# A change to a kernel

A Trainium2 kernel in Tile for eight cores. Each change is traced through the code before it is run; then its result is given, and at the end why.

## The inputs

From the reference program:

~~~python
kernel_name = 'mk_adj_resnorm_d2_adj_r2_ba421a'
~~~

The reference program's inputs, by name, type and shape, before any split over the cores:

~~~text
x: bfloat16 [4096, 256]
adj: bfloat16 [4096, 4096]
L0_gnn_W: bfloat16 [256, 256]
L0_gnn_b: bfloat16 [256]
L1_gnn_W: bfloat16 [256, 256]
~~~

## The kernel

This version passes the check below.

~~~python
import math
from concourse import mybir
import concourse.bass as bass
from concourse.libnrt import PhysicalAddress, get_dma_mask_from_physical, logical_to_physical_core_id
from concourse.masks import make_identity
BF = mybir.dt.bfloat16
F32 = mybir.dt.float32
ALU = mybir.AluOpType
ACTF = mybir.ActivationFunctionType
AX = mybir.AxisListType.X
P = 128
GROUPS = [list(range(8))]
LN_EPS = 1e-5
CLIP = 1.0 - 1e-7
ARTANH_CAP = 8.317766166719343
ATANH_STEP = 2.0 * ARTANH_CAP - math.log(2.0) - 5.0 * math.log(10.0)
def input_shard_spec():
    return {"adj": (("core_a", "core_b", "hbm"), None)}
def kernel(tc, ins, outs):
    nc = tc.nc
    adj, x = ins["adj"], ins["x"]
    w0, b0, w1 = ins["L0_gnn_W"], ins["L0_gnn_b"], ins["L1_gnn_W"]
    out = outs[0]
    V, A, G, T, S = nc.vector, nc.scalar, nc.gpsimd, nc.tensor, nc.sync
    with tc.sbuf_pool(name="sb", bufs=1) as sb, tc.psum_pool(name="ps", bufs=1) as ps:
        A.preload_act_table_set("natural_log_exp_and_others")
        def st(shape, dt, name):
            return sb.tile(shape, dt, name=name)
        def pt(tag, shape, dt, bufs):
            return ps.tile(shape, dt, name=tag, tag=tag, bufs=bufs)
        ident = st([P, P], BF, "ident")
        make_identity(nc, ident[:])
        identf = st([P, P], F32, "identf")
        V.tensor_copy(identf[:], ident[:])
        sel = st([32, 4], F32, "sel")
        V.reduce_sum(out=sel[:], in_=identf[0:32, 0:32].rearrange("p (r j) -> p j r", j=4), axis=AX)
        def const(v, name):
            t_ = st([P, 1], F32, name)
            G.memset(t_[:], v)
            return t_
        one, tiny, small, ln8 = const(1.0, "one"), const(6e-20, "tiny"), const(1e-18, "small"), const(math.log(8.0), "ln8")
        xk = [st([P, 4, 256], BF, f"xk{r}") for r in range(8)]
        AB = [st([P, 4, 512], BF, f"AB{r}") for r in range(8)]
        degp = st([P, 8, 4], F32, "degp")
        w0s, w1s = st([P, 2, 256], BF, "w0s"), st([P, 2, 256], BF, "w1s")
        brow = st([1, 256], BF, "brow")
        xo = st([P, 4, 512], BF, "xo")
        pid = G.partition_id()
        def lx(r, q):
            q.dma_start(out=xk[r][:], in_=x[r * 512:(r + 1) * 512, :].rearrange("(c p) f -> p c f", p=P))
        ATq = [st([P, n, 512], BF, f"AT{q}") for q, n in enumerate((4, 4, 8, 8, 4, 4))]
        AT = [ATq[q][:, 4 * o:4 * o + 4, :] for q, o in ((0, 0), (1, 0), (2, 0), (2, 1), (3, 0), (3, 1), (4, 0), (5, 0))]
        nat = [st([P, 4, 512], BF, f"nat{q}") for q in range(2)]
        def load_t(q, r):
            S.dma_start_transpose(out=ATq[q][:], in_=adj[:, r * 512:r * 512 + ATq[q].shape[1] * P])
        def load_n(q, r):
            S.dma_start(out=nat[q][:], in_=adj[:, r * 512:(r + 1) * 512].rearrange("(i p) k -> p i k", p=P))
        with tc.manual_schedule(engines={mybir.EngineType.SP}):
            lx(0, S)
            load_n(0, 0)
            load_n(1, 7)
            A.dma_start(out=w1s[:], in_=w1[:, :].rearrange("(c p) f -> p c f", p=P))
            A.dma_start(out=w0s[:], in_=w0[:, :].rearrange("(c p) f -> p c f", p=P))
            A.dma_start(out=brow[:], in_=b0[:].rearrange("(o f) -> o f", o=1))
            lx(7, A)
            load_t(1, 1)
            lx(1, A)
            G.dma_start(out=xo[:, :, 0:256], in_=x[bass.ds(pid * 512, 512), :].rearrange("(c p) f -> p c f", p=P))
            load_t(2, 2)
            lx(2, S)
            load_t(3, 4)
            load_t(4, 6)
            for r in range(3, 7):
                lx(r, S)
        on = st([P, P], BF, "on")
        V.memset(on[:], 1.0 / 256.0)
        wz = st([P, 256], BF, "wz")
        V.memset(wz[:], 0.5)
        first = st([P, P], BF, "first")
        V.memset(first[:], 0.0)
        V.memset(first[:, 0:1], 1.0)
        w1c = st([P, 2, 256], BF, "w1c")
        ww = st([P, 2, 512], BF, "ww")
        bb = st([P, 512], BF, "bb")
        V.memset(bb[:], 0.0)
        def prep_w1():
            cm = pt("tp", [P, 512], F32, 1)
            for c in range(2):
                T.matmul(cm[:, 0:256], on[:], w1s[:, c, :], start=(c == 0), stop=(c == 1))
            for c in range(2):
                V.tensor_tensor(out=w1c[:, c, :], in0=w1s[:, c, :], in1=cm[:, 0:256], op=ALU.subtract)
        def prep_w0():
            w0t_ps = pt("tp", [P, 4, 256], BF, 1)
            for g in range(2):
                for f in range(2):
                    T.transpose(w0t_ps[:, g, f * P:(f + 1) * P], w0s[:, f, g * P:(g + 1) * P], ident[:])
            w0t = st([P, 2, 256], BF, "w0t")
            A.copy(w0t[:], w0t_ps[:, 0:2, :])
            V.tensor_copy(ww[:, :, 0:256], w0s[:])
            bc = pt("tp", [P, 2], F32, 1)
            for g in range(2):
                T.matmul(bc[:, g:g + 1], brow[0:1, g * P:(g + 1) * P], ident[0:1, 0:1], start=True, stop=True)
            bcol = st([P, 2], BF, "bcol")
            A.copy(bcol[:], bc[:])
            V.tensor_copy(bb[0:1, 0:256], brow[:])
            for f in range(2):
                m = pt("ym", [P, 512], F32, 2)
                for g in range(2):
                    T.matmul(m[:, 0:256], w0t[:, g, f * P:(f + 1) * P], w1c[:, g, :], start=(g == 0), stop=(g == 1))
                A.copy(ww[:, f, 256:512], m[:, 0:256])
            m = pt("ym", [P, 512], F32, 2)
            for g in range(2):
                T.matmul(m[0:1, 0:256], bcol[:, g:g + 1], w1c[:, g, :], start=(g == 0), stop=(g == 1))
            A.copy(bb[0:1, 256:512], m[0:1, 0:256])
        def prep_x():
            xt = st([P, 2, 512], BF, "xt")
            xt_ps = pt("tp", [P, 2, 512], BF, 1)
            for g in range(2):
                for t in range(4):
                    T.transpose(xt_ps[:, g, t * P:(t + 1) * P], xo[:, t, g * P:(g + 1) * P], ident[:])
            A.copy(xt[:], xt_ps[:])
            for h in range(2):
                m = pt("ym", [P, 2, 256], F32, 2)
                for i in range(2):
                    for g in range(2):
                        t = 2 * h + i
                        T.matmul(m[:, i, :], xt[:, g, t * P:(t + 1) * P], w1c[:, g, :], start=(g == 0), stop=(g == 1))
                A.copy(xo[:, 2 * h:2 * h + 2, 256:512], m[:])
        dsend, drecv = st([32, P], F32, "dsend"), st([32, P], F32, "drecv")
        pay = [st([P, 258], BF, f"pay{t}") for t in range(4)]
        every = [st([P, 8, 258], BF, f"every{t}") for t in range(4)]
        res = [st([P, 2, 256], BF, f"res{h}") for h in range(2)]
        allres = [st([P, 8, 2, 256], BF, f"allres{h}") for h in range(2)]
        for t in range(4):
            G.memset(pay[t][:, 257:258], 1.0)
        V.memset(allres[0][:], 0.0)
        G.memset(allres[1][:], 0.0)
        with tc.collective(replica_groups=GROUPS, shared_outs=[t_[:] for t_ in [drecv] + every + allres], sems=9) as cc:
            z = [[pt("acc", [P, 512], F32, 4) for _ in range(2)] for _ in range(2)]
            rsum = pt("rs", [P, 512], F32, 1)
            nz, ns = [0, 0], [0]
            def binarize(src, dst, acc):
                V.tensor_scalar(out=dst, in0=src, scalar1=0.0, scalar2=None, op0=ALU.not_equal, op1=ALU.add, accum_out=acc)
            def binz(r):
                for j in range(4):
                    binarize(AT[r][:, j, :], AB[r][:, j, :], degp[:, r, j:j + 1])
            def zz(r, hs):
                for j in range(4):
                    for h in hs:
                        for g in range(2):
                            T.matmul(z[h][g][:, 0:256], xk[r][:, j, g * P:(g + 1) * P], AB[r][:, j, h * 256:(h + 1) * 256], start=(nz[h] == 0), stop=(nz[h] == 31))
                        nz[h] += 1
            def rows(r):
                for j in range(4):
                    T.matmul(rsum[:], first[:], AB[r][:, j, :], start=(ns[0] == 0), stop=(ns[0] == 31))
                    ns[0] += 1
            def flip(q):
                for c in range(2):
                    tp = pt("ym", [P, 2, 512], BF, 2)
                    for j in range(2):
                        for i in range(4):
                            T.transpose(tp[:, j, i * P:(i + 1) * P], nat[q][:, i, (2 * c + j) * P:(2 * c + j + 1) * P], ident[:])
                    for j in range(2):
                        binarize(tp[:, j, :], AB[7 * q][:, 2 * c + j, :], degp[:, 7 * q, 2 * c + j:2 * c + j + 1])
                    A.copy(AT[7 * q][:, 2 * c:2 * c + 2, :], tp[:])
            def warm(lhs, rhs, n):
                tp = pt("tp", [P, 256], F32, 1)
                for _ in range(n):
                    T.matmul(tp[:], lhs, rhs, start=True, stop=True)
            both = (0, 1)
            with tc.manual_schedule(engines={mybir.EngineType.DVE, mybir.EngineType.Activation, mybir.EngineType.PE}):
                warm(on[:], wz[:], 16)
                prep_w1()
                flip(0)
                rows(0)
                zz(0, both)
                flip(1)
                rows(7)
                prep_w0()
                zz(7, both)
                binz(1)
                rows(1)
                zz(1, both)
                prep_x()
                warm(AB[1][:, 3, 0:P], xk[0][:, 0, 0:256], 10)
                for r in range(2, 7):
                    binz(r)
                rows(2)
                rows(3)
                zz(2, both)
                rows(4)
                rows(5)
                rows(6)
                d_ps = pt("tp", [32, P], F32, 1)
                T.matmul(d_ps[:], degp[:].rearrange("p r j -> p (r j)"), identf[:], start=True, stop=True)
                V.tensor_copy(dsend[:], d_ps[:])
                rsrow = st([P, 512], BF, "rsrow")
                A.copy(rsrow[:], rsum[:])
                for r in range(3, 7):
                    zz(r, (0,))
            cc.remote_dma_broadcast_einops(drecv[:], dsend[:], remote_sem=cc.sems[0], rearrange="R (S j) p -> S (R j) p")
            cc.wait_inc(cc.sems[0], 16, acquire=[drecv[:]])
            dg, d2e = st([P, 4], F32, "deg"), st([P, 4], F32, "d2e")
            dd = [st([P, P], BF, f"dd{t}") for t in range(4)]
            def degrees():
                dp = pt("tp", [P, 4], F32, 1)
                T.matmul(dp[:], drecv[:], sel[:], start=True, stop=True)
                V.tensor_copy(dg[:], dp[:])
                for t in range(2):
                    V.tensor_scalar(out=dd[t][:], in0=ident[:], scalar1=dg[:, t:t + 1], scalar2=None, op0=ALU.mult)
                V.scalar_tensor_tensor(out=d2e[:], in0=dg[:], scalar=LN_EPS, in1=dg[:], op0=ALU.mult, op1=ALU.mult)
            c0 = st([P, 4], F32, "c0")
            x1 = [st([P, 256], F32, f"x1_{t}") for t in range(4)]
            floor = math.log(1e-20 / 256.0)
            def layer0(h):
                s2 = lambda name, *k: st([P, *(k or (2,))], F32, f"{name}{h}")
                ts = (2 * h, 2 * h + 1)
                zt = st([P, 2, 256], BF, f"zt{h}")
                A.copy(zt[:, 0, :], z[h][0][:, 0:256])
                V.tensor_copy(zt[:, 1, :], z[h][1][:, 0:256])
                tags = (("ym", 2),) * 2 + (("acc", 4),) * 2 if h == 0 else (("acc", 4),) * 2 + (("tp", 1), ("rs", 1))
                ym = [[pt(tags[2 * i + c][0], [P, 256], F32, tags[2 * i + c][1]) for c in range(2)] for i in range(2)]
                for i, t in enumerate(ts):
                    for c in (1, 0):
                        T.matmul(ym[i][c][:], rsrow[:, t * P:(t + 1) * P], bb[:, c * 256:(c + 1) * 256], start=True, stop=False)
                        for g in range(2):
                            T.matmul(ym[i][c][:], zt[:, g, i * P:(i + 1) * P], ww[:, g, c * 256:(c + 1) * 256], start=False, stop=False)
                if h == 0:
                    degrees()
                for i, t in enumerate(ts):
                    for c in (1, 0):
                        T.matmul(ym[i][c][:], dd[t][:], xo[:, t, c * 256:(c + 1) * 256], start=False, stop=True)
                yield
                mv, pk = s2("mv", 2, 2), s2("pk", 3, 2)
                for i in range(2):
                    bs = s2(f"bs{i}_", 6)
                    V.bn_stats(bs[:], ym[i][0][:])
                    junk = sb.tile([P, 256], BF, name="junk", tag="junk", bufs=2)
                    A.activation(junk[:], ym[i][1][:], ACTF.Square, scale=1.0 / 16.0, accum_out=pk[:, 0, i:i + 1])
                    V.bn_aggr(mv[:, i, :], bs[:])
                V.tensor_tensor(out=pk[:, 2, :], in0=mv[:, :, 1], in1=d2e[:, 2 * h:2 * h + 2], op=ALU.add)
                V.tensor_scalar(out=pk[:, 1, :], in0=mv[:, :, 1], scalar1=1e-24, scalar2=None, op0=ALU.max)
                V.tensor_scalar(out=pk[:, 0, :], in0=pk[:, 0, :], scalar1=1e-24, scalar2=None, op0=ALU.max)
                yield
                L = s2("L", 3, 2)
                A.activation(L[:], pk[:], ACTF.Ln, scale=2.0 ** 20)
                V.scalar_tensor_tensor(out=L[:, 0:2, :], in0=L[:, 2:3, :].to_broadcast([P, 2, 2]), scalar=floor, in1=L[:, 0:2, :], op0=ALU.add, op1=ALU.max)
                D = s2("D", 2, 2)
                V.tensor_tensor(out=D[:], in0=L[:, 0:2, :], in1=L[:, 1:3, :], op=ALU.subtract)
                ex = s2("ex", 2, 2)
                A.activation(ex[:], D[:], ACTF.Exp, scale=0.5)
                iq, ms, rs = s2("iq"), s2("ms"), s2("rs")
                G.tensor_tensor(out=ms[:], in0=L[:, 0, :], in1=L[:, 2, :], op=ALU.subtract)
                A.activation(iq[:], L[:, 0, :], ACTF.Exp, scale=-0.5)
                G.tensor_scalar(out=ms[:], in0=ms[:], scalar1=floor + 1e-5, scalar2=32.0, op0=ALU.is_gt, op1=ALU.mult)
                G.tensor_tensor(out=iq[:], in0=iq[:], in1=ms[:], op=ALU.mult)
                yield
                yv, lp, lm, u2 = s2("yv"), s2("lp"), s2("lm"), s2("u2")
                V.tensor_scalar(out=yv[:], in0=ex[:, 1, :], scalar1=16.0, scalar2=CLIP, op0=ALU.mult, op1=ALU.min)
                A.activation(lp[:], yv[:], ACTF.Ln, bias=one[:])
                A.activation(lm[:], yv[:], ACTF.Ln, scale=-1.0, bias=one[:])
                V.tensor_tensor(out=u2[:], in0=lp[:], in1=lm[:], op=ALU.subtract)
                V.tensor_tensor(out=u2[:], in0=u2[:], in1=ex[:, 0, :], op=ALU.mult)
                yield
                ee, ei, sh, ch = s2("ee"), s2("ei"), s2("sh"), s2("ch")
                A.activation(ee[:], u2[:], ACTF.Exp)
                A.activation(ei[:], u2[:], ACTF.Exp, scale=-1.0)
                A.activation(rs[:], L[:, 2, :], ACTF.Exp, scale=-0.5)
                V.tensor_tensor(out=sh[:], in0=ee[:], in1=ei[:], op=ALU.subtract)
                G.tensor_tensor(out=ch[:], in0=ee[:], in1=ei[:], op=ALU.add)
                V.tensor_tensor(out=sh[:], in0=sh[:], in1=iq[:], op=ALU.mult)
                for i, t in enumerate(ts):
                    G.tensor_scalar(out=pay[t][:, 256:257], in0=ch[:, i:i + 1], scalar1=0.5, scalar2=1e-15 - 1.0, op0=ALU.mult, op1=ALU.max)
                A.activation(pay[ts[0]][:, 0:256], ym[0][1][:], ACTF.Copy, scale=sh[:, 0:1])
                V.tensor_scalar(out=pay[ts[1]][:, 0:256], in0=ym[1][1][:], scalar1=sh[:, 1:2], scalar2=None, op0=ALU.mult)
                for t in ts:
                    cc.remote_dma_broadcast_einops(every[t][:], pay[t][:], remote_sem=cc.sems[1 + t], repeat="R p f -> S p R f")
                yield
                V.tensor_scalar(out=rs[:], in0=rs[:], scalar1=1024.0, scalar2=None, op0=ALU.mult)
                for i, t in enumerate(ts):
                    V.tensor_scalar(out=x1[t][:], in0=ym[i][0][:], scalar1=mv[:, i, 0:1], scalar2=rs[:, i:i + 1], op0=ALU.subtract, op1=ALU.mult)
                G.tensor_tensor(out=c0[:, 2 * h:2 * h + 2], in0=ex[:, 1, :], in1=ex[:, 1, :], op=ALU.mult)
                G.tensor_scalar(out=c0[:, 2 * h:2 * h + 2], in0=c0[:, 2 * h:2 * h + 2], scalar1=LN_EPS, scalar2=None, op0=ALU.add)
            with tc.manual_schedule(engines={mybir.EngineType.DVE, mybir.EngineType.Activation, mybir.EngineType.PE}):
                c_0, c_1 = layer0(0), layer0(1)
                next(c_0)
                for r in range(3, 7):
                    zz(r, (1,))
                next(c_0)
                for t in range(2, 4):
                    V.tensor_scalar(out=dd[t][:], in0=ident[:], scalar1=dg[:, t:t + 1], scalar2=None, op0=ALU.mult)
                next(c_0)
                next(c_0)
                next(c_0)
                next(c_1)
                next(c_0, None)
                for _ in c_1:
                    pass
            w = [pt(("acc", "ym")[t // 2], [P, 512], F32, (4, 2)[t // 2]) for t in range(4)]
            nw = [0] * 4
            def wmm(t, j, r):
                T.matmul(w[t][:, 0:258], AT[r][:, j, t * P:(t + 1) * P], every[j][:, r, :], start=(nw[t] == 0), stop=(nw[t] == 31))
                nw[t] += 1
            def chunk(t, js):
                for j in js:
                    for r in range(8):
                        wmm(t, j, r)
            LS = {}
            def layer1_tile(t):
                h, i = divmod(t, 2)
                if i == 0:
                    for k, sh in dict(da=(2, 2), sg=(2, 2), sgn=(2,), ssn=(2,), rm=(2, 2), c1=(2,)).items():
                        LS[k] = st([P, *sh], F32, f"{k}_{h}")
                L_, n = LS, w[t][:, 0:256]
                r_ = LS[f"r{t}"] = st([P, 256], F32, f"r_{t}")
                V.tensor_copy(L_["da"][:, :, i], w[t][:, 256:258])
                V.tensor_scalar(out=L_["sg"][:, :, i], in0=L_["da"][:, :, i], scalar1=0.0, scalar2=0.5, op0=ALU.is_ge, op1=ALU.subtract)
                V.tensor_tensor(out=L_["sgn"][:, i:i + 1], in0=L_["sg"][:, 0, i:i + 1], in1=L_["sg"][:, 1, i:i + 1], op=ALU.mult)
                junk = sb.tile([P, 256], BF, name="junk", tag="junk", bufs=2)
                A.activation(junk[:], n, ACTF.Square, accum_out=L_["ssn"][:, i:i + 1])
                A.activation(r_[:], n, ACTF.Relu, scale=L_["sgn"][:, i:i + 1])
            def layer1_stats(t):
                h, i = divmod(t, 2)
                bs = st([P, 6], F32, f"bs_{t}")
                V.bn_stats(bs[:], LS[f"r{t}"][:])
                junk3 = sb.tile([P, 256], BF, name="junk3", tag="junk3", bufs=2)
                V.scalar_tensor_tensor(out=junk3[:], in0=LS[f"r{t}"][:], scalar=1.0 / 128.0, in1=x1[t][:], op0=ALU.mult, op1=ALU.mult, accum_out=LS["c1"][:, i:i + 1])
                V.bn_aggr(LS["rm"][:, i, :], bs[:])
            def layer1_pair(h):
                s2 = lambda name, k=1: st([P, 2] if k == 1 else [P, k, 2], F32, f"{name}_{h}")
                ts = (2 * h, 2 * h + 1)
                da, sg, ssn, rm, c1 = (LS[k] for k in ("da", "sg", "ssn", "rm", "c1"))
                rd, ah, tq, om, cl, nh = s2("rd"), s2("ah"), s2("tq"), s2("om", 2), s2("cl"), s2("nh")
                V.tensor_tensor(out=rd[:], in0=da[:, 0, :], in1=da[:, 0, :], op=ALU.mult)
                V.tensor_tensor(out=ah[:], in0=da[:, 1, :], in1=sg[:, 1, :], op=ALU.mult)
                V.tensor_scalar(out=rd[:], in0=rd[:], scalar1=1e-20, scalar2=None, op0=ALU.max)
                V.reciprocal(rd[:], rd[:])
                lt, lo_, th = s2("lt", 3), s2("lo"), s2("th", 3)
                V.tensor_tensor(out=tq[:], in0=ssn[:], in1=rd[:], op=ALU.mult)
                A.activation(lt[:, 0, :], tq[:], ACTF.Ln, bias=tiny[:])
                V.tensor_scalar(out=om[:, 0, :], in0=tq[:], scalar1=-1.0, scalar2=1.0, op0=ALU.mult, op1=ALU.add)
                A.activation(lt[:, 1, :], lt[:, 0, :], ACTF.Exp, scale=0.5)
                V.tensor_scalar(out=om[:, 1, :], in0=om[:, 0, :], scalar1=1e-10, scalar2=None, op0=ALU.max)
                A.activation(lo_[:], om[:, 1, :], ACTF.Ln)
                V.tensor_scalar(out=cl[:], in0=om[:, 0, :], scalar1=-2e-5, scalar2=ATANH_STEP, op0=ALU.is_lt, op1=ALU.mult)
                A.activation(lt[:, 2, :], lt[:, 1, :], ACTF.Ln, bias=one[:])
                layer1_stats(ts[1])
                yield
                V.scalar_tensor_tensor(out=nh[:], in0=lo_[:], scalar=-0.5, in1=cl[:], op0=ALU.mult, op1=ALU.add)
                V.tensor_tensor(out=th[:, 0, :], in0=lt[:, 2, :], in1=nh[:], op=ALU.add)
                m2, lss, dl, rho, ip = s2("m2"), s2("lss", 2), s2("dl"), s2("rho"), s2("ip", 2)
                V.tensor_tensor(out=m2[:], in0=rm[:, :, 0], in1=rm[:, :, 0], op=ALU.mult)
                V.scalar_tensor_tensor(out=th[:, 1, :], in0=th[:, 0, :], scalar=2.0 * ARTANH_CAP, in1=ah[:], op0=ALU.min, op1=ALU.mult)
                V.tensor_tensor(out=m2[:], in0=m2[:], in1=rm[:, :, 1], op=ALU.add)
                A.activation(lss[:, 0, :], ssn[:], ACTF.Ln, bias=small[:])
                A.activation(lss[:, 1, :], m2[:], ACTF.Ln, scale=256.0, bias=small[:])
                V.tensor_tensor(out=dl[:], in0=lss[:, 1, :], in1=lss[:, 0, :], op=ALU.subtract)
                A.activation(rho[:], dl[:], ACTF.Exp, scale=0.5, bias=ln8[:])
                A.activation(ip[:, 0, :], lss[:, 1, :], ACTF.Exp, scale=-0.5)
                V.scalar_tensor_tensor(out=th[:, 2, :], in0=th[:, 1, :], scalar=ARTANH_CAP, in1=rho[:], op0=ALU.min, op1=ALU.mult)
                e, g = s2("e", 3), s2("g")
                A.activation(e[:, 0, :], th[:, 2, :], ACTF.Exp)
                V.tensor_scalar(out=ip[:, 1, :], in0=ip[:, 0, :], scalar1=-2.0, scalar2=None, op0=ALU.mult)
                V.tensor_scalar(out=e[:, 1, :], in0=e[:, 0, :], scalar1=1.0, scalar2=None, op0=ALU.add)
                V.reciprocal(e[:, 2, :], e[:, 1, :])
                V.scalar_tensor_tensor(out=g[:], in0=e[:, 2, :], scalar=-0.5, in1=ip[:, 1, :], op0=ALU.add, op1=ALU.mult)
                yield
                vr, mn = s2("vr", 3), s2("mn")
                for i, t in enumerate(ts):
                    V.tensor_scalar(out=vr[:, 0, i:i + 1], in0=g[:, i:i + 1], scalar1=rm[:, i, 1:2], scalar2=c1[:, i:i + 1], op0=ALU.mult, op1=ALU.add)
                    A.activation(vr[:, 1, i:i + 1], vr[:, 0, i:i + 1], ACTF.Ln, scale=g[:, i:i + 1], bias=c0[:, t:t + 1])
                A.activation(vr[:, 2, :], vr[:, 1, :], ACTF.Exp, scale=-0.5)
                x2 = [st([P, 256], F32, f"x2_{t}") for t in ts]
                V.tensor_tensor(out=mn[:], in0=g[:], in1=rm[:, :, 0], op=ALU.mult)
                for i, t in enumerate(ts):
                    V.scalar_tensor_tensor(out=x2[i][:], in0=LS[f"r{t}"][:], scalar=g[:, i:i + 1], in1=x1[t][:], op0=ALU.mult, op1=ALU.add)
                for i, t in enumerate(ts):
                    V.tensor_scalar(out=res[h][:, i, :], in0=x2[i][:], scalar1=mn[:, i:i + 1], scalar2=vr[:, 2, i:i + 1], op0=ALU.subtract, op1=ALU.mult)
            def deliver(t):
                for arm in tc.SwitchCoreId([mybir.EngineType.Pool], n=128):
                    rank = arm.logical % 8
                    if rank == 0:
                        total = 0
                        for k in range(1, 8):
                            src = logical_to_physical_core_id(arm.logical + k, arm.node_id_4, trn_type="TRN2")
                            total += get_dma_mask_from_physical(src, int(arm) % 128).bit_count()
                        cc.wait_inc(cc.sems[5 + t], total, acquire=[allres[t][:]])
                    else:
                        dst = logical_to_physical_core_id(arm.logical - rank, arm.node_id_4, trn_type="TRN2")
                        to = PhysicalAddress.from_phys(dst, node_id=arm.node_id_4)
                        cc.remote_dma(allres[t][:, rank, :, :], res[t][:], remote_sem=cc.sems[5 + t], pid=to.pnc, routing_id=to.rid,
                                      dma_engine_mask=get_dma_mask_from_physical(int(arm) % 128, dst))
                rows = out[:, :].rearrange("(r h i p) f -> h p r i f", r=8, h=2, p=P)[t]
                S.dma_start(out=rows[:, 0, :, :], in_=res[t][:])
                for i in range(2):
                    S.dma_start(out=rows[:, 1:8, i, :], in_=allres[t][:, 1:8, i, :])
            for j in range(4):
                cc.wait_inc(cc.sems[1 + j], 16, acquire=[every[j][:]])
            lo, hi = (0, 1), (2, 3)
            chunk(0, lo)
            chunk(1, lo)
            chunk(2, lo)
            chunk(0, hi)
            chunk(1, hi)
            chunk(2, hi)
            chunk(3, lo + hi)
            with tc.manual_schedule(engines={mybir.EngineType.DVE, mybir.EngineType.Activation}):
                layer1_tile(0)
                layer1_stats(0)
                layer1_tile(1)
                p_0, p_1 = layer1_pair(0), layer1_pair(1)
                next(p_0)
                layer1_tile(2)
                next(p_0)
                next(p_0, None)
                layer1_stats(2)
                layer1_tile(3)
                for _ in p_1:
                    pass
            deliver(0)
            deliver(1)
~~~

## The check

Each version is built for the chip and then run in the instruction-level simulator with its race detector on. The run must end, and the outputs must be finite and agree with the reference within bounds. A version can fail by a data race, a semaphore race, a deadlock, NaN or inf, wrong values, a read of memory that it has not written, or a refusal by the build. The simulator fills memory that was never written with NaN and refuses most reads of bytes that still belong to an earlier tile. Tile gives a tile its slot at its first write; tiles of one tag take their slots in the order in which the code first writes them, while other ready work may be reordered; a deadlock over slots is found when the kernel is built.

## Change 1, to the kernel above

~~~diff
--- before.py
+++ after.py
@@ -1,3 +1,4 @@
+import heapq
 import math
 from concourse import mybir
 import concourse.bass as bass
@@ -89,20 +90,21 @@
                 T.matmul(cm[:, 0:256], on[:], w1s[:, c, :], start=(c == 0), stop=(c == 1))
             for c in range(2):
                 V.tensor_tensor(out=w1c[:, c, :], in0=w1s[:, c, :], in1=cm[:, 0:256], op=ALU.subtract)
-        def prep_w0():
+        w0t = st([P, 2, 256], BF, "w0t")
+        def prep_w0a():
             w0t_ps = pt("tp", [P, 4, 256], BF, 1)
             for g in range(2):
                 for f in range(2):
                     T.transpose(w0t_ps[:, g, f * P:(f + 1) * P], w0s[:, f, g * P:(g + 1) * P], ident[:])
-            w0t = st([P, 2, 256], BF, "w0t")
             A.copy(w0t[:], w0t_ps[:, 0:2, :])
             V.tensor_copy(ww[:, :, 0:256], w0s[:])
+            V.tensor_copy(bb[0:1, 0:256], brow[:])
+        def prep_w0b():
             bc = pt("tp", [P, 2], F32, 1)
             for g in range(2):
                 T.matmul(bc[:, g:g + 1], brow[0:1, g * P:(g + 1) * P], ident[0:1, 0:1], start=True, stop=True)
             bcol = st([P, 2], BF, "bcol")
             A.copy(bcol[:], bc[:])
-            V.tensor_copy(bb[0:1, 0:256], brow[:])
             for f in range(2):
                 m = pt("ym", [P, 512], F32, 2)
                 for g in range(2):
@@ -112,13 +114,14 @@
             for g in range(2):
                 T.matmul(m[0:1, 0:256], bcol[:, g:g + 1], w1c[:, g, :], start=(g == 0), stop=(g == 1))
             A.copy(bb[0:1, 256:512], m[0:1, 0:256])
-        def prep_x():
-            xt = st([P, 2, 512], BF, "xt")
+        xt = st([P, 2, 512], BF, "xt")
+        def prep_xa():
             xt_ps = pt("tp", [P, 2, 512], BF, 1)
             for g in range(2):
                 for t in range(4):
                     T.transpose(xt_ps[:, g, t * P:(t + 1) * P], xo[:, t, g * P:(g + 1) * P], ident[:])
             A.copy(xt[:], xt_ps[:])
+        def prep_xb():
             for h in range(2):
                 m = pt("ym", [P, 2, 256], F32, 2)
                 for i in range(2):
@@ -129,13 +132,15 @@
         dsend, drecv = st([32, P], F32, "dsend"), st([32, P], F32, "drecv")
         pay = [st([P, 258], BF, f"pay{t}") for t in range(4)]
         every = [st([P, 8, 258], BF, f"every{t}") for t in range(4)]
-        res = [st([P, 2, 256], BF, f"res{h}") for h in range(2)]
-        allres = [st([P, 8, 2, 256], BF, f"allres{h}") for h in range(2)]
+        groups = ((0, 1), (2,), (3,))
+        res = [st([P, len(ts), 256], BF, f"res{q}") for q, ts in enumerate(groups)]
+        allres = [st([P, 8, len(ts), 256], BF, f"allres{q}") for q, ts in enumerate(groups)]
         for t in range(4):
             G.memset(pay[t][:, 257:258], 1.0)
         V.memset(allres[0][:], 0.0)
-        G.memset(allres[1][:], 0.0)
-        with tc.collective(replica_groups=GROUPS, shared_outs=[t_[:] for t_ in [drecv] + every + allres], sems=9) as cc:
+        for q in range(1, 3):
+            G.memset(allres[q][:], 0.0)
+        with tc.collective(replica_groups=GROUPS, shared_outs=[t_[:] for t_ in [drecv] + every + allres], sems=8) as cc:
             z = [[pt("acc", [P, 512], F32, 4) for _ in range(2)] for _ in range(2)]
             rsum = pt("rs", [P, 512], F32, 1)
             nz, ns = [0, 0], [0]
@@ -150,10 +155,18 @@
                         for g in range(2):
                             T.matmul(z[h][g][:, 0:256], xk[r][:, j, g * P:(g + 1) * P], AB[r][:, j, h * 256:(h + 1) * 256], start=(nz[h] == 0), stop=(nz[h] == 31))
                         nz[h] += 1
+            def rowmm(rhs):
+                T.matmul(rsum[:], first[:], rhs, start=(ns[0] == 0), stop=(ns[0] == 16))
+                ns[0] += 1
+            f1 = {}
+            def fold(r):
+                f2 = sb.tile([P, 2, 512], BF, name="f2", tag="f2", bufs=2)
+                V.tensor_tensor(out=f2[:], in0=AB[r][:, 0:2, :], in1=AB[r][:, 2:4, :], op=ALU.add)
+                f1[r] = st([P, 512], BF, f"f1_{r}")
+                V.tensor_tensor(out=f1[r][:], in0=f2[:, 0, :], in1=f2[:, 1, :], op=ALU.add)
             def rows(r):
                 for j in range(4):
-                    T.matmul(rsum[:], first[:], AB[r][:, j, :], start=(ns[0] == 0), stop=(ns[0] == 31))
-                    ns[0] += 1
+                    rowmm(AB[r][:, j, :])
             def flip(q):
                 for c in range(2):
                     tp = pt("ym", [P, 2, 512], BF, 2)
@@ -172,32 +185,44 @@
                 warm(on[:], wz[:], 16)
                 prep_w1()
                 flip(0)
-                rows(0)
+                fold(0)
                 zz(0, both)
+                prep_w0a()
                 flip(1)
-                rows(7)
-                prep_w0()
+                prep_w0b()
+                rowmm(f1[0][:])
                 zz(7, both)
+                fold(7)
                 binz(1)
-                rows(1)
+                prep_xa()
+                rowmm(f1[7][:])
                 zz(1, both)
-                prep_x()
-                warm(AB[1][:, 3, 0:P], xk[0][:, 0, 0:256], 10)
-                for r in range(2, 7):
-                    binz(r)
-                rows(2)
+                fold(1)
+                prep_xb()
+                rowmm(f1[1][:])
+                warm(AB[1][:, 3, 0:P], xk[0][:, 0, 0:256], 8)
+                binz(2)
+                binz(3)
+                fold(2)
+                zz(2, both)
                 rows(3)
-                zz(2, both)
+                rowmm(f1[2][:])
+                binz(4)
                 rows(4)
+                binz(5)
                 rows(5)
-                rows(6)
+                binz(6)
+                zz(3, (0,))
                 d_ps = pt("tp", [32, P], F32, 1)
                 T.matmul(d_ps[:], degp[:].rearrange("p r j -> p (r j)"), identf[:], start=True, stop=True)
                 V.tensor_copy(dsend[:], d_ps[:])
+                fold(6)
+                zz(4, (0,))
+                rowmm(f1[6][:])
                 rsrow = st([P, 512], BF, "rsrow")
                 A.copy(rsrow[:], rsum[:])
-                for r in range(3, 7):
-                    zz(r, (0,))
+                zz(5, (0,))
+                zz(6, (0,))
             cc.remote_dma_broadcast_einops(drecv[:], dsend[:], remote_sem=cc.sems[0], rearrange="R (S j) p -> S (R j) p")
             cc.wait_inc(cc.sems[0], 16, acquire=[drecv[:]])
             dg, d2e = st([P, 4], F32, "deg"), st([P, 4], F32, "d2e")
@@ -216,20 +241,19 @@
                 s2 = lambda name, *k: st([P, *(k or (2,))], F32, f"{name}{h}")
                 ts = (2 * h, 2 * h + 1)
                 zt = st([P, 2, 256], BF, f"zt{h}")
+                tags = (("ym", 2),) * 2 + (("tp", 1), ("rs", 1)) if h == 0 else (("acc", 4),) * 4
+                if h == 0:
+                    degrees()
                 A.copy(zt[:, 0, :], z[h][0][:, 0:256])
                 V.tensor_copy(zt[:, 1, :], z[h][1][:, 0:256])
-                tags = (("ym", 2),) * 2 + (("acc", 4),) * 2 if h == 0 else (("acc", 4),) * 2 + (("tp", 1), ("rs", 1))
                 ym = [[pt(tags[2 * i + c][0], [P, 256], F32, tags[2 * i + c][1]) for c in range(2)] for i in range(2)]
-                for i, t in enumerate(ts):
-                    for c in (1, 0):
-                        T.matmul(ym[i][c][:], rsrow[:, t * P:(t + 1) * P], bb[:, c * 256:(c + 1) * 256], start=True, stop=False)
-                        for g in range(2):
-                            T.matmul(ym[i][c][:], zt[:, g, i * P:(i + 1) * P], ww[:, g, c * 256:(c + 1) * 256], start=False, stop=False)
-                if h == 0:
-                    degrees()
-                for i, t in enumerate(ts):
-                    for c in (1, 0):
-                        T.matmul(ym[i][c][:], dd[t][:], xo[:, t, c * 256:(c + 1) * 256], start=False, stop=True)
+                banks = [(i, t, c, slice(c * 256, (c + 1) * 256)) for i, t in enumerate(ts) for c in (1, 0)]
+                for i, t, c, f in banks:
+                    T.matmul(ym[i][c][:], rsrow[:, t * P:(t + 1) * P], bb[:, f], start=True, stop=False)
+                    T.matmul(ym[i][c][:], dd[t][:], xo[:, t, f], start=False, stop=False)
+                for i, t, c, f in banks:
+                    for g in range(2):
+                        T.matmul(ym[i][c][:], zt[:, g, i * P:(i + 1) * P], ww[:, g, f], start=False, stop=(g == 1))
                 yield
                 mv, pk = s2("mv", 2, 2), s2("pk", 3, 2)
                 for i in range(2):
@@ -296,7 +320,7 @@
                 next(c_0, None)
                 for _ in c_1:
                     pass
-            w = [pt(("acc", "ym")[t // 2], [P, 512], F32, (4, 2)[t // 2]) for t in range(4)]
+            w = [pt(tag, [P, 512], F32, nb) for tag, nb in (("ym", 2), ("ym", 2), ("tp", 1), ("rs", 1))]
             nw = [0] * 4
             def wmm(t, j, r):
                 T.matmul(w[t][:, 0:258], AT[r][:, j, t * P:(t + 1) * P], every[j][:, r, :], start=(nw[t] == 0), stop=(nw[t] == 31))
@@ -305,78 +329,92 @@
                 for j in js:
                     for r in range(8):
                         wmm(t, j, r)
-            LS = {}
-            def layer1_tile(t):
-                h, i = divmod(t, 2)
-                if i == 0:
-                    for k, sh in dict(da=(2, 2), sg=(2, 2), sgn=(2,), ssn=(2,), rm=(2, 2), c1=(2,)).items():
-                        LS[k] = st([P, *sh], F32, f"{k}_{h}")
-                L_, n = LS, w[t][:, 0:256]
-                r_ = LS[f"r{t}"] = st([P, 256], F32, f"r_{t}")
-                V.tensor_copy(L_["da"][:, :, i], w[t][:, 256:258])
-                V.tensor_scalar(out=L_["sg"][:, :, i], in0=L_["da"][:, :, i], scalar1=0.0, scalar2=0.5, op0=ALU.is_ge, op1=ALU.subtract)
-                V.tensor_tensor(out=L_["sgn"][:, i:i + 1], in0=L_["sg"][:, 0, i:i + 1], in1=L_["sg"][:, 1, i:i + 1], op=ALU.mult)
-                junk = sb.tile([P, 256], BF, name="junk", tag="junk", bufs=2)
-                A.activation(junk[:], n, ACTF.Square, accum_out=L_["ssn"][:, i:i + 1])
-                A.activation(r_[:], n, ACTF.Relu, scale=L_["sgn"][:, i:i + 1])
-            def layer1_stats(t):
-                h, i = divmod(t, 2)
-                bs = st([P, 6], F32, f"bs_{t}")
-                V.bn_stats(bs[:], LS[f"r{t}"][:])
-                junk3 = sb.tile([P, 256], BF, name="junk3", tag="junk3", bufs=2)
-                V.scalar_tensor_tensor(out=junk3[:], in0=LS[f"r{t}"][:], scalar=1.0 / 128.0, in1=x1[t][:], op0=ALU.mult, op1=ALU.mult, accum_out=LS["c1"][:, i:i + 1])
-                V.bn_aggr(LS["rm"][:, i, :], bs[:])
-            def layer1_pair(h):
-                s2 = lambda name, k=1: st([P, 2] if k == 1 else [P, k, 2], F32, f"{name}_{h}")
-                ts = (2 * h, 2 * h + 1)
-                da, sg, ssn, rm, c1 = (LS[k] for k in ("da", "sg", "ssn", "rm", "c1"))
-                rd, ah, tq, om, cl, nh = s2("rd"), s2("ah"), s2("tq"), s2("om", 2), s2("cl"), s2("nh")
+            def layer1(q):
+                ts = groups[q]
+                n = len(ts)
+                sq = lambda name, *k: st([P, *k, n], F32, f"{name}_{q}")
+                da, sg, sgn, ssn, sr, ssr = sq("da", 2), sq("sg", 2), sq("sgn"), sq("ssn"), sq("sr"), sq("ssr")
+                rd, ah, tq, om, cl, nh = sq("rd"), sq("ah"), sq("tq"), sq("om", 2), sq("cl"), sq("nh")
+                lt, lo_, th, lss = sq("lt", 3), sq("lo"), sq("th", 3), sq("lss", 2)
+                rm, c1, c2, mm = sq("rm"), sq("c1"), sq("c2"), sq("mm")
+                dl, rho, ip, e, g = sq("dl"), sq("rho"), sq("ip", 2), sq("e", 3), sq("g")
+                vr, mn = sq("vr", 3), sq("mn")
+                r_ = [st([P, 256], F32, f"r_{t}") for t in ts]
+                def junk(dt=BF):
+                    return sb.tile([P, 256], dt, name="junk", tag="junk", bufs=3)[:]
+                def product(i, t):
+                    V.scalar_tensor_tensor(out=junk(), in0=r_[i][:], scalar=1.0 / 128.0, in1=x1[t][:], op0=ALU.mult, op1=ALU.mult, accum_out=c1[:, i:i + 1])
+                for i, t in enumerate(ts):
+                    V.tensor_copy(da[:, :, i], w[t][:, 256:258])
+                    A.activation(junk(), w[t][:, 0:256], ACTF.Square, accum_out=ssn[:, i:i + 1])
+                    V.tensor_scalar(out=sg[:, :, i], in0=da[:, :, i], scalar1=0.0, scalar2=0.5, op0=ALU.is_ge, op1=ALU.subtract)
+                    V.tensor_tensor(out=sgn[:, i:i + 1], in0=sg[:, 0, i:i + 1], in1=sg[:, 1, i:i + 1], op=ALU.mult)
+                    A.activation(r_[i][:], w[t][:, 0:256], ACTF.Relu, scale=sgn[:, i:i + 1], accum_out=sr[:, i:i + 1])
+                    if i + 1 < n:
+                        yield 1.0
+                        A.activation(junk(), r_[i][:], ACTF.Square, accum_out=ssr[:, i:i + 1])
+                        product(i, t)
+                        yield 1.1
                 V.tensor_tensor(out=rd[:], in0=da[:, 0, :], in1=da[:, 0, :], op=ALU.mult)
                 V.tensor_tensor(out=ah[:], in0=da[:, 1, :], in1=sg[:, 1, :], op=ALU.mult)
                 V.tensor_scalar(out=rd[:], in0=rd[:], scalar1=1e-20, scalar2=None, op0=ALU.max)
                 V.reciprocal(rd[:], rd[:])
-                lt, lo_, th = s2("lt", 3), s2("lo"), s2("th", 3)
+                yield 0.9
                 V.tensor_tensor(out=tq[:], in0=ssn[:], in1=rd[:], op=ALU.mult)
+                V.scalar_tensor_tensor(out=junk(), in0=r_[-1][:], scalar=1.0, in1=r_[-1][:], op0=ALU.mult, op1=ALU.mult, accum_out=ssr[:, n - 1:n])
+                yield 0.1
                 A.activation(lt[:, 0, :], tq[:], ACTF.Ln, bias=tiny[:])
+                A.activation(lss[:, 0, :], ssn[:], ACTF.Ln, bias=small[:])
+                A.activation(lt[:, 1, :], lt[:, 0, :], ACTF.Exp, scale=0.5)
+                yield 0.3
                 V.tensor_scalar(out=om[:, 0, :], in0=tq[:], scalar1=-1.0, scalar2=1.0, op0=ALU.mult, op1=ALU.add)
-                A.activation(lt[:, 1, :], lt[:, 0, :], ACTF.Exp, scale=0.5)
                 V.tensor_scalar(out=om[:, 1, :], in0=om[:, 0, :], scalar1=1e-10, scalar2=None, op0=ALU.max)
+                V.tensor_scalar(out=cl[:], in0=om[:, 0, :], scalar1=-2e-5, scalar2=ATANH_STEP, op0=ALU.is_lt, op1=ALU.mult)
+                A.activation(lss[:, 1, :], ssr[:], ACTF.Ln, bias=small[:])
                 A.activation(lo_[:], om[:, 1, :], ACTF.Ln)
-                V.tensor_scalar(out=cl[:], in0=om[:, 0, :], scalar1=-2e-5, scalar2=ATANH_STEP, op0=ALU.is_lt, op1=ALU.mult)
                 A.activation(lt[:, 2, :], lt[:, 1, :], ACTF.Ln, bias=one[:])
-                layer1_stats(ts[1])
-                yield
-                V.scalar_tensor_tensor(out=nh[:], in0=lo_[:], scalar=-0.5, in1=cl[:], op0=ALU.mult, op1=ALU.add)
-                V.tensor_tensor(out=th[:, 0, :], in0=lt[:, 2, :], in1=nh[:], op=ALU.add)
-                m2, lss, dl, rho, ip = s2("m2"), s2("lss", 2), s2("dl"), s2("rho"), s2("ip", 2)
-                V.tensor_tensor(out=m2[:], in0=rm[:, :, 0], in1=rm[:, :, 0], op=ALU.mult)
-                V.scalar_tensor_tensor(out=th[:, 1, :], in0=th[:, 0, :], scalar=2.0 * ARTANH_CAP, in1=ah[:], op0=ALU.min, op1=ALU.mult)
-                V.tensor_tensor(out=m2[:], in0=m2[:], in1=rm[:, :, 1], op=ALU.add)
-                A.activation(lss[:, 0, :], ssn[:], ACTF.Ln, bias=small[:])
-                A.activation(lss[:, 1, :], m2[:], ACTF.Ln, scale=256.0, bias=small[:])
+                yield 0.2
                 V.tensor_tensor(out=dl[:], in0=lss[:, 1, :], in1=lss[:, 0, :], op=ALU.subtract)
                 A.activation(rho[:], dl[:], ACTF.Exp, scale=0.5, bias=ln8[:])
                 A.activation(ip[:, 0, :], lss[:, 1, :], ACTF.Exp, scale=-0.5)
-                V.scalar_tensor_tensor(out=th[:, 2, :], in0=th[:, 1, :], scalar=ARTANH_CAP, in1=rho[:], op0=ALU.min, op1=ALU.mult)
-                e, g = s2("e", 3), s2("g")
-                A.activation(e[:, 0, :], th[:, 2, :], ACTF.Exp)
+                yield 0.2
+                V.scalar_tensor_tensor(out=nh[:], in0=lo_[:], scalar=-0.5, in1=cl[:], op0=ALU.mult, op1=ALU.add)
+                if n == 1:
+                    V.tensor_scalar(out=th[:, 0, :], in0=lt[:, 2, :], scalar1=nh[:], scalar2=2.0 * ARTANH_CAP, op0=ALU.add, op1=ALU.min)
+                    V.tensor_scalar(out=th[:, 1, :], in0=th[:, 0, :], scalar1=ah[:], scalar2=ARTANH_CAP, op0=ALU.mult, op1=ALU.min)
+                    A.activation(e[:, 0, :], th[:, 1, :], ACTF.Exp, scale=rho[:])
+                else:
+                    V.tensor_tensor(out=th[:, 0, :], in0=lt[:, 2, :], in1=nh[:], op=ALU.add)
+                    yield 0.2
+                    V.scalar_tensor_tensor(out=th[:, 1, :], in0=th[:, 0, :], scalar=2.0 * ARTANH_CAP, in1=ah[:], op0=ALU.min, op1=ALU.mult)
+                    yield 0.2
+                    V.scalar_tensor_tensor(out=th[:, 2, :], in0=th[:, 1, :], scalar=ARTANH_CAP, in1=rho[:], op0=ALU.min, op1=ALU.mult)
+                    A.activation(e[:, 0, :], th[:, 2, :], ACTF.Exp)
+                V.tensor_scalar(out=rm[:], in0=sr[:], scalar1=1.0 / 256.0, scalar2=None, op0=ALU.mult)
                 V.tensor_scalar(out=ip[:, 1, :], in0=ip[:, 0, :], scalar1=-2.0, scalar2=None, op0=ALU.mult)
+                V.tensor_tensor(out=mm[:], in0=rm[:], in1=rm[:], op=ALU.mult)
+                product(n - 1, ts[-1])
+                V.scalar_tensor_tensor(out=c2[:], in0=ssr[:], scalar=1.0 / 256.0, in1=mm[:], op0=ALU.mult, op1=ALU.subtract)
+                yield 0.5
                 V.tensor_scalar(out=e[:, 1, :], in0=e[:, 0, :], scalar1=1.0, scalar2=None, op0=ALU.add)
+                yield 0.2
                 V.reciprocal(e[:, 2, :], e[:, 1, :])
+                yield 0.2
                 V.scalar_tensor_tensor(out=g[:], in0=e[:, 2, :], scalar=-0.5, in1=ip[:, 1, :], op0=ALU.add, op1=ALU.mult)
-                yield
-                vr, mn = s2("vr", 3), s2("mn")
-                for i, t in enumerate(ts):
-                    V.tensor_scalar(out=vr[:, 0, i:i + 1], in0=g[:, i:i + 1], scalar1=rm[:, i, 1:2], scalar2=c1[:, i:i + 1], op0=ALU.mult, op1=ALU.add)
+                yield 0.2
+                for i, t in enumerate(ts):
+                    V.tensor_scalar(out=vr[:, 0, i:i + 1], in0=g[:, i:i + 1], scalar1=c2[:, i:i + 1], scalar2=c1[:, i:i + 1], op0=ALU.mult, op1=ALU.add)
                     A.activation(vr[:, 1, i:i + 1], vr[:, 0, i:i + 1], ACTF.Ln, scale=g[:, i:i + 1], bias=c0[:, t:t + 1])
+                V.tensor_tensor(out=mn[:], in0=g[:], in1=rm[:], op=ALU.mult)
                 A.activation(vr[:, 2, :], vr[:, 1, :], ACTF.Exp, scale=-0.5)
                 x2 = [st([P, 256], F32, f"x2_{t}") for t in ts]
-                V.tensor_tensor(out=mn[:], in0=g[:], in1=rm[:, :, 0], op=ALU.mult)
-                for i, t in enumerate(ts):
-                    V.scalar_tensor_tensor(out=x2[i][:], in0=LS[f"r{t}"][:], scalar=g[:, i:i + 1], in1=x1[t][:], op0=ALU.mult, op1=ALU.add)
-                for i, t in enumerate(ts):
-                    V.tensor_scalar(out=res[h][:, i, :], in0=x2[i][:], scalar1=mn[:, i:i + 1], scalar2=vr[:, 2, i:i + 1], op0=ALU.subtract, op1=ALU.mult)
-            def deliver(t):
+                for i, t in enumerate(ts):
+                    V.scalar_tensor_tensor(out=x2[i][:], in0=r_[i][:], scalar=g[:, i:i + 1], in1=x1[t][:], op0=ALU.mult, op1=ALU.add)
+                    yield 0.4
+                for i, t in enumerate(ts):
+                    V.tensor_scalar(out=res[q][:, i, :], in0=x2[i][:], scalar1=mn[:, i:i + 1], scalar2=vr[:, 2, i:i + 1], op0=ALU.subtract, op1=ALU.mult)
+                    yield 0.3
+            def deliver(q):
                 for arm in tc.SwitchCoreId([mybir.EngineType.Pool], n=128):
                     rank = arm.logical % 8
                     if rank == 0:
@@ -384,16 +422,17 @@
                         for k in range(1, 8):
                             src = logical_to_physical_core_id(arm.logical + k, arm.node_id_4, trn_type="TRN2")
                             total += get_dma_mask_from_physical(src, int(arm) % 128).bit_count()
-                        cc.wait_inc(cc.sems[5 + t], total, acquire=[allres[t][:]])
+                        cc.wait_inc(cc.sems[5 + q], total, acquire=[allres[q][:]])
                     else:
                         dst = logical_to_physical_core_id(arm.logical - rank, arm.node_id_4, trn_type="TRN2")
                         to = PhysicalAddress.from_phys(dst, node_id=arm.node_id_4)
-                        cc.remote_dma(allres[t][:, rank, :, :], res[t][:], remote_sem=cc.sems[5 + t], pid=to.pnc, routing_id=to.rid,
+                        cc.remote_dma(allres[q][:, rank, :, :], res[q][:], remote_sem=cc.sems[5 + q], pid=to.pnc, routing_id=to.rid,
                                       dma_engine_mask=get_dma_mask_from_physical(int(arm) % 128, dst))
-                rows = out[:, :].rearrange("(r h i p) f -> h p r i f", r=8, h=2, p=P)[t]
-                S.dma_start(out=rows[:, 0, :, :], in_=res[t][:])
-                for i in range(2):
-                    S.dma_start(out=rows[:, 1:8, i, :], in_=allres[t][:, 1:8, i, :])
+                at = out[:, :].rearrange("(r t p) f -> t p r f", r=8, p=P)
+                for i, t in enumerate(groups[q]):
+                    S.dma_start(out=at[t][:, 0, :], in_=res[q][:, i, :])
+                for i, t in enumerate(groups[q]):
+                    S.dma_start(out=at[t][:, 1:8, :], in_=allres[q][:, 1:8, i, :])
             for j in range(4):
                 cc.wait_inc(cc.sems[1 + j], 16, acquire=[every[j][:]])
             lo, hi = (0, 1), (2, 3)
@@ -405,17 +444,12 @@
             chunk(2, hi)
             chunk(3, lo + hi)
             with tc.manual_schedule(engines={mybir.EngineType.DVE, mybir.EngineType.Activation}):
-                layer1_tile(0)
-                layer1_stats(0)
-                layer1_tile(1)
-                p_0, p_1 = layer1_pair(0), layer1_pair(1)
-                next(p_0)
-                layer1_tile(2)
-                next(p_0)
-                next(p_0, None)
-                layer1_stats(2)
-                layer1_tile(3)
-                for _ in p_1:
-                    pass
-            deliver(0)
-            deliver(1)
+                chains = [layer1(q) for q in range(3)]
+                heap = [(2.1, 0), (8.4, 1), (12.6, 2)]
+                while heap:
+                    at, q = heapq.heappop(heap)
+                    step = next(chains[q], None)
+                    if step is not None:
+                        heapq.heappush(heap, (at + step, q))
+            for q in range(3):
+                deliver(q)
~~~

### Trace

1. The hunks, in order.
   - `import heapq`: Python at build time only.
   - `prep_w0` becomes `prep_w0a` and `prep_w0b`. `w0t` is hoisted and the `bb[0:1, 0:256]` copy moves earlier. Tags `tp` and `ym`.
   - `prep_x` becomes `prep_xa` and `prep_xb`, with `xt` hoisted.
   - `res`/`allres` become three groups, (0,1), (2,) and (3,). `sems=9` becomes 8.
   - `rowmm` and `fold` are new. `fold` uses tag `f2` (two slots) and tiles `f1_r`. `rsum` now stops at 16.
   - The schedule of the first manual block inside the collective is reordered.
   - `layer0`: `degrees()` moves first, `ym` gets new tags, and the accumulation order changes.
   - `w` moves to `ym, ym, tp, rs`.
   - Layer 1 is rewritten as generators driven by a heap. `junk` has `bufs=3`, and bn_stats is replaced by sums.
   - `deliver(q)` covers three groups and uses a new view of `out`.

2. Does `rsum` open and close once? The calls are `rowmm` for f1[0], f1[7], f1[1] (ns 0, 1, 2), `rows(3)` (3 to 6), f1[2] (7), `rows(4)` (8 to 11), `rows(5)` (12 to 15) and f1[6] (16). `start` holds at 0 and `stop=(ns[0] == 16)` holds at the last call. Every r from 0 to 7 appears once. `A.copy(rsrow[:], rsum[:])` follows f1[6]. Closed.

3. Are the folds exact, and written before they are read? `AB` holds 0 or 1, so `f2` holds at most 2 and `f1` at most 4, exact in bf16. On VectorE `fold(0)` follows the four binarize calls of `flip(0)`, and `fold(7)` follows `flip(1)`. `fold(1)` follows `binz(1)`, `fold(2)` follows `binz(2)`, and `fold(6)` follows `binz(6)` and the `dsend` copy. Each precedes its `rowmm` in the code. Two `f2` slots suffice, since the second add of each fold ends its tile. Both operands are SBUF bf16 on 128 partitions starting at 0, so no quadrant differs.

4. Do the `z` groups still count to 32? For h=0, `zz` runs on 0, 7, 1, 2, then 3, 4, 5, 6 singly: 8 × 4 = 32. For h=1, four with `both`, then `for r in range(3, 7): zz(r, (1,))`, again 32. Each reads an `AB[r]` binarized earlier. `degp` is complete at `d_ps`, because `binz(6)` stands before that matmul.

5. Can the split preparation deadlock over `tp` or `ym`? `tp` is first written by warm, `cm`, `w0t_ps`, `bc`, `xt_ps`, warm, `d_ps`. Each previous tile's reader is earlier in the code: `cm` by the subtracts, `w0t_ps` by `A.copy(w0t...)`, `bc` by `bcol`, `xt_ps` by `A.copy(xt...)`. `ym` is two tiles of `flip(0)`, two of `flip(1)`, three in `prep_w0b` and two in `prep_xb`. The third `m` in `prep_w0b` waits for the first `A.copy(ww...)`, which needs only `w0t` and `w1c`. No wait points forward in program order.

6. Who writes the moved reads? `prep_w0b` reads `w0t` after `prep_w0a` filled both g halves. The `bb` row is written after the memset of all of `bb`, and `xt` is filled before `prep_xb`. All three names are now in the enclosing scope.

7. `layer0(0)`: `degrees()` writes `dp` in `tp`, after the `d_ps` copy freed it. `ym[1][0]` takes `tp` after `V.tensor_copy(dg[:], dp[:])`. `ym[1][1]` takes `rs` after `A.copy(rsrow...)`. The two `ym` slots come from `prep_xb`, whose `xo` copies are earlier on ScalarE. `dd[0]` and `dd[1]` exist before their matmul. TensorE waits on `drecv` here, but `dsend` and its broadcast depend only on earlier work, so cores cannot wait on each other in a ring.

8. Flags: each bank sees the `rsrow` matmul with `start=True`, then `dd`, then two `ww` with `stop=(g == 1)`. Each group has its own bank, so no `first_mm` clears another group. The sum is the same four terms.

9. `layer0(1)`: all four `ym` are `acc`, the four slots of `z`. z[0] is freed by the copies to `zt0`, z[1] by the copies to `zt1`. The `zt1` copies come before the new tiles' first writes and need only the `zz(r, (1,))` already queued on TensorE. `dd[2]` and `dd[3]` are made before `next(c_1)`. Five yields match five `next(c_0)` calls before the final one.

10. `w`: w[0], w[1] follow the `ym` tiles of `layer0(0)`, w[2] follows `tp`, w[3] follows `rs`. All four predecessors end with c_0, whose last `x1` read is traced by `next(c_0, None)`. TensorE never depends on layer 1, so the heap order cannot block it. Each `w[t]` gets 32 matmuls (two chunks of 16, or one of 32) of 258 fp32, 1032 bytes, inside one bank.

11. Semaphores: `cc.sems` indices are 0, 1 to 4 (`1 + t`) and 5, 6, 7 (`5 + q`). Eight suffice; the earlier nine covered indices up to 6. Each delivery index serves one wait, and `total` still counts the same seven senders' masks.

12. Heap: entries (2.1, 0), (8.4, 1), (12.6, 2). The first trip runs chain 0, pushed back at 3.1, then 4.2. The trips go on until `next` gives None for each. Within a chain the code order is unchanged, and a tie compares q, an integer. Reads of `w[3]` by chain 2 wait on TensorE.

13. `junk`: layer 0 keeps `bufs=2` for tag `junk` and layer 1 asks `bufs=3`. Would the build refuse it? The printed lines show no rule; the Trainium skill does not say. The tiles have one shape and dtype and no readers, so with either count a slot frees when its sole writer ends. A residual risk.

14. Layer 1 arithmetic. `rm` is `sr/256`, and `c2` is `ssr/256 - mm`, the variance bn_aggr gave. Old `lss` took 256·(mean² + var), which is `ssr`. For i=0 of the pair ScalarE squares into `ssr`; for the last tile VectorE does, before `lss[:, 1, :]`. `product` fills `c1` for every i before `vr`. Cancellation: g·|r| is tanh(θ/2), so the mean of g²r² is at most 1/256; an fp32 error of about 1e-9 sits under `c0`, at least 1e-5. The Ln argument stays positive.

15. The n=1 branch: `nh`, `ah`, `rho` are [P, 1], legal as per-partition scalars. A pointer beside an immediate fits the Trainium skill's VectorE scalar-operand page, which says an immediate is fp32 whatever the other scalar's dtype. min(lt + nh, 2·cap), then min(·ah, cap), then Exp with `scale=rho` equals the old chain. `th[:, 2, :]` is unwritten but unread there. Accumulators are fp32.

16. Output: `"(r t p) f -> t p r f"` gives row r·512 + t·128 + p, the old h, i index with t = 2h + i. `at[t][:, 1:8, :]` matches `allres[q][:, 1:8, i, :]`, [128, 7, 256]. All `allres` tiles are memset before the collective, in bytes equal to the old pair.

17. Growth is `f2` 4 KiB, `f1` 5 KiB and small tiles. The large tiles (`AB` 32, `AT` 32, `xk` 16, `every` 16.1, `allres` 16 KiB, and the rest) total about 150 KiB against roughly 208 KiB. Names such as `f1_0`, `r_0`, `c2_0` do not repeat.

18. Weighing: no race, cycle or unwritten read was found. The riskiest new access is the reuse of `tp` and `rs` by `ym[1][*]` and then `w[2]`, `w[3]`, closed by the `dg` and `rsrow` copies and by `next(c_0, None)`. What remains is the two `bufs` values of `junk`. A pass is the forecast.

Verdict before the run: it passes the check (chance of passing: 79 in 100).

### Result

The version was refused by the build.

~~~text
AssertionError: In a pool, same tags must have the same bufs, align_bytes and offset, but bufs 3 != 2 or align_bytes 32 != 32 or offset None != None for junk
~~~

## Trying a fix

Step 13 of the trace named this fault. For tag `junk` in pool `sb`, the message's 3 is `bufs=3` in the change's `layer1`, and its 2 is `bufs=2` in `layer0`. Alignments 32 and offsets None agree. Raising `layer0`'s count keeps the change's three slots.

~~~diff
--- before.py
+++ after.py
@@ -260,5 +260,5 @@
                     bs = s2(f"bs{i}_", 6)
                     V.bn_stats(bs[:], ym[i][0][:])
-                    junk = sb.tile([P, 256], BF, name="junk", tag="junk", bufs=2)
+                    junk = sb.tile([P, 256], BF, name="junk", tag="junk", bufs=3)
                     A.activation(junk[:], ym[i][1][:], ACTF.Square, scale=1.0 / 16.0, accum_out=pk[:, 0, i:i + 1])
                     V.bn_aggr(mv[:, i, :], bs[:])
~~~

Both places that allocate `junk` now ask for 3 slots of the same shape and dtype. The other shared tags agree: `f2` 2, `acc` 4, `ym` 2, `tp` 1, `rs` 1. A third slot of 512 bytes per partition existed in neither count's overflow range, against about 150 KiB used of 208. The remaining risk is a fault that the refusal hid, in the reused PSUM slots or the numerics of the summed variance; the trace found none, so a pass is likely. Chance of passing: 85 in 100.

The patched version passed the check.

The run confirms that one count of 3 for `junk` gets past the build and passes the check in the simulator, though the patched version was not run on a chip. The patch cures the fault and gives up no overlap or part of the change, for 512 more bytes per partition than two slots take. The figure of about 150 KiB given before the run is too low: the printed SBUF tiles add up to roughly 170 KiB per partition. The third slot fits because that is still under 208 KiB, and the remark about an overflow range adds nothing. Setting the helper in `layer1` to `bufs=2` would also make the counts agree, untested, at the cost of its third slot.

## Why change 1 failed

All tiles of one tag in one pool must carry the same `bufs`, `align_bytes` and `offset`; the rule is the assertion's own text, and here only `bufs` differs. The tag's slots belong to the pool `sb`, so a request in `layer0` binds one in `layer1`. Before the change, `layer0` and `layer1_tile` both asked for `bufs=2`, and the other scratch tile had its own tag, `junk3`.

On a chip. The build refuses this version, so no program exists and nothing reaches a chip.

The trace in hindsight. Step 13 found the right pair and asked the right question, then turned to slot lifetimes: "with either count a slot frees when its sole writer ends". That answers a question about waiting, not about what one tag may declare. Since a tag's tiles share one set of slots, two counts leave no single number to allocate. The printed code pointed the same way: every `pt` call for `acc` passes 4, for `ym` 2, for `tp` and `rs` 1, and the new `tags` and `w` lists repeat those numbers. Step 18 named the same residue and still forecast a pass.

Step 11 also slipped, without effect: `sems=9` gave indices 0 to 8, of which the earlier kernel used 0 to 6. Step 17's total of about 150 KiB is too low as well, also without effect: the tiles listed there come to about 112 KiB, and the rest bring the sum to roughly 170 KiB, still under 208.

To carry over. When a change adds or edits a tile request with an explicit tag, compare its `bufs`, `align_bytes` and `offset` with every other request for that tag in the same pool, including code the change leaves alone; a difference in any of them is refused at build.
